# A change to a kernel

A Trainium2 kernel in raw Bass. Each change is traced through the code before it is run; then its result is given, and at the end why.

## The kernel

This version passes the check below. Parts that the changes do not touch are left out, as marked.

~~~python
import itertools
from contextlib import ExitStack
import concourse.bass as bass
from concourse import mybir
P = 128
F32 = mybir.dt.float32
F32R = mybir.dt.float32r
BF16 = mybir.dt.bfloat16
I32 = mybir.dt.int32
U32 = mybir.dt.uint32
U16 = mybir.dt.uint16
ALU = mybir.AluOpType
ACT = mybir.ActivationFunctionType
AX = mybir.AxisListType.X
# ... lines 15 to 20 left out
WIN = 6
RUN = 2
def rgat(nc, x, src, dst, etype, W1, q1, k1, b1, W2, q2, k2, b2, out):
    N, F = x.shape
    E = src.shape[0]
    R = W1.shape[0]
    H = q1.shape[1]
    HD = F // H
    KT = F // P
    NT = (N + P - 1) // P
    NP = NT * P
    U1 = 2 * R * NT
    TAIL = N - (NT - 1) * P
    RS = R * NT
    HP = H // 2
    QC = 2 * R * H
    QC2 = 2 * R
    HC = F // 2 + QC2
    HF = F // 2
    EP = 80
    EC = E // EP
# ... lines 42 to 47 stand in the diff
    XB = 2 * (HD + 1)
    DH = NP // 2
    DT = NT // 2
    XO = 8
    XW = 2 * (F + XO)
    CUTS = [(128, 128, 128, 128), (128, 128, 128), (128, 128, 98)]
    NPART = len(CUTS)
    NS = [len(c) for c in CUTS]
    M0 = [0] + list(itertools.accumulate(NS))
    STARTS = [0] + list(itertools.accumulate(c for cuts in CUTS for c in cuts))
    SUBS = [[(STARTS[M0[g] + i], STARTS[M0[g] + i + 1]) for i in range(NS[g])] for g in range(NPART)]
# ... lines 59 to 65 stand in the diff
    LASTU = [max(u for u, (b, t) in enumerate(UNITS) if b == b_) for b_ in range(2 * R)]
    QKB = 3
    UNITS1 = [(b, t) for b in range(2 * R) for t in range(NT)]
    code_d = nc.dram_tensor("code_d", [E + PADL], F32).ap()
    xr_d = nc.dram_tensor("xr_d", [RS, 2, P, XB], F32).ap()
    xr2_d = nc.dram_tensor("xr2_d", [RS, P, 2, F + XO], F32).ap()
    ab_d = nc.dram_tensor("ab_d", [QC, NP], F32).ap()
    ab2_d = nc.dram_tensor("ab2_d", [QC2, NP], F32).ap()
    with ExitStack() as ctx:
        def sb(name, shape, dt=F32):
            return ctx.enter_context(nc.sbuf_tensor(name, shape, dt))
        def sem(name):
            return ctx.enter_context(nc.semaphore(name))
        Ct = sb("Ct", [P, RS, NP], U16)
        xT_at = nc.sbuf_base
        xflat = sb("xT", [P, NT // 2 * XW])[:, 0:KT * NP]
        xT = xflat.rearrange("p (k s) -> p k s", k=KT)
        xTt = xflat.rearrange("p (t k s) -> p t k s", t=NT, k=KT)
        ident = sb("ident", [P, P])
# ... lines 85 to 94 left out
        onesf = sb("onesf", [P, XO])
# ... lines 96 to 113 left out
        small = sb("small", [P, 64])
        smalli = sb("smalli", [P, 8], U32)
        ps = [ctx.enter_context(nc.psum_tensor(f"ps{i}", [P, 512], F32)) for i in range(8)]
        def cut(at, n):
            assert at + n <= ARENA, (at, n)
            return ar[:, at:at + n]
        WS = KT * F
        wslot = [cut(i * WS, WS).rearrange("p (k f) -> p k f", k=KT) for i in range(2)]
        pos = [2 * WS]
        def take(n):
            pos[0] += n
            return cut(pos[0] - n, n)
        NE = 2 * RUN * SW
        NB = max(NE, EC)
        rowb_at = pos[0]
        dsti, srci, eti = (take(EC).bitcast(I32) for _ in range(3))
        rowb = cut(rowb_at, 2 * EC).rearrange("p (s c) -> p s c", s=2)
        code = take(EC)
        tmpf = take(EC)
        runb = take(2 * RUNL).rearrange("p (s c) -> p s c", s=2)
# ... lines 134 to 142 stand in the diff
        ohs = [oh_s[:, i, :] for i in range(NOH)]
        ohm_s = take(NOH * WM // 2).bitcast(BF16).rearrange("p (n m) -> p n m", n=NOH)
        ohm = [ohm_s[:, i, :] for i in range(NOH)]
        x_sb = Ct[:, :, :].rearrange("p a b -> p (a b)")[:, 0:2 * NT * F].bitcast(F32).rearrange("p (t f) -> p t f", t=NT)
        wqs = take(F)
        B0_AT = ARENA - KT * (HF + QC)
        assert pos[0] <= B0_AT, (pos[0], B0_AT)
        w_b0 = cut(B0_AT, KT * (HF + QC)).rearrange("p (k c) -> p k c", k=KT)
        wqk1 = w_b0[:, :, HF:HF + QC]
        pos[0] = 2 * WS
        NCN = 4
        Mk = [take(H * NP).rearrange("p (h d) -> p h d", h=H) for _ in range(2)]
        cneg = [take(NP // 2).bitcast(BF16) for _ in range(NCN)]
# ... lines 156 to 212 left out
        g2 = [take(PART), cut(AT_ROW, PART)]
        assert pos[0] <= AT_W
        pos[0] = AT_A1
        NSUB = max(NS)
        st6 = take(NSUB * 12).rearrange("p (t s) -> p t s", t=NSUB)
        mv = small[:, 40:40 + NSUB * 2].rearrange("p (t s) -> p t s", t=NSUB)
        xres = [cut(AT_STG + i * F, F) for i in range(4)] + [b1b] + [misc[:, i * F:(i + 1) * F] for i in range(2)]
        NXR = len(xres)
        assert AT_STG + 4 * F <= AT_RAW
# ... lines 222 to 225 left out
        NX2 = len(x2ring)
        def x2_slot(s):
            return s % NX2, s // NX2 + 1
        LOADS = list(range(NPART * RS))
        AFTER = {s - NX2: s for s in LOADS[NX2:]}
# ... lines 231 to 237 stand in the diff
        xb_ready o_norm x_rest w2_hi_ready w2_ready xt_hi_ready xt_lo_ready
        dot col_sum col_hi col_lo mk2_mask mk2_step mk2_tr mk2_red row_in""".split()
        S = {n: sem(n) for n in names}
        w_in = [sem(f"w_in{i}") for i in range(2)]
        w_first = [sem(f"w_first{i}") for i in range(R)]
# ... lines 243 to 252 left out
        def layer(H, qv, wqk, qk, ks, mk, mx, ab, C, abd, n):
# ... lines 254 to 269 left out
        MAX2 = {u: min(RS, 3 * (u - QK_AT) // 2) for u in range(QK_AT, NU)}
# ... lines 271 to 273 left out
        ROWS_AT, STAT_AT, BIAS_AT = 1, 3, 24
        TILE_BANKS = ((0, 1), (2, 7), (4, 5), (6, 3))
        TILE_PAIR = [(0, 1, 2, 3), (0, 1, 2), (3, 0, 1)]
        DEV_AT, SCALE_AT, NORM_AT, STORE_AT = 18, 19, 21, 23
        NG1 = 4
# ... lines 279 to 293 stand in the diff
                {54: (0, 10)}]
        MKB = (6, 7, 0, 1)
        RED_AT = 3
        AB1_AT = 55
        HT_AT = [0, 3, 6]
        HT_OUT_AT = [4, 7, 9]
        XG = 4
        NB_X = 3 * KT
        XBK = (0, 1, 3)
        def bank1(g, i):
            return ps[(DT * g + i) % 8]
# ... lines 305 to 307 left out
        def unit1_bank(u):
            return ps[2 + u % NB1]
# ... lines 310 to 333 left out
        def _(sp):
            for t, a in ((dsti, dst), (srci, src), (eti, etype)):
                sp.dma_start(t[0:EP, :], a.rearrange("(p c) -> p c", p=EP)).then_inc(S["edges_in"], 16)
            sp.dma_start(qv1[:, :, 0:H], q1.rearrange("(k p) h -> p k h", p=P), allow_slow_non_contiguous=True).then_inc(S["qv_in"], 16)
            sp.dma_start(qv1[:, :, H:2 * H], k1.rearrange("(k p) h -> p k h", p=P), allow_slow_non_contiguous=True).then_inc(S["qv_in"], 16)
# ... lines 339 to 345 left out
            def load_w(n):
                if n >= 2:
                    sp.wait_ge(*used(n - 2))
                sp.dma_start(weights(n), W1[n % R].rearrange("(k p) f -> p k f", p=P)).then_inc(w_in[n % 2], 16)
            def load_w2(b):
                if b >= 2:
                    sp.wait_ge(S["t_done"], U1 + LASTU[b - 2] + 1)
                w = W2[b // 2].rearrange("(k p) f -> p k f", p=P)[:, :, (b % 2) * HF:(b % 2 + 1) * HF]
                sp.dma_start(w2_raw[b % 2][:, :, 0:HF], w).then_inc(w2_in[b % 2], 16)
            def load_raw(c):
                r, b, k0 = c // (2 * CPH), c // CPH % 2, c % CPH * KR
                if c >= NRAW:
                    sp.wait_ge(S["dot"], 2 * KR * (c - NRAW + 1))
# ... lines 359 to 366 stand in the diff
                sp.dma_start(lay.abd[:, :], lay.rows[0:lay.C, :]).then_inc(S["ab_out"], 16)
                sp.wait_ge(S["ab_out"], 16 * (lay.n + 1))
            def load_ab1(g, r):
                hp, dh = group1(g)
                c = r * 8 + hp * 4
# ... lines 372 to 386 left out
            for i in range(NS1):
                sp.wait_ge(xr_out[i], 16 * U1 // NS1)
            sp.dma_start(b1b[:, :], b1.rearrange("(a f) -> a f", a=1).broadcast_to([P, F])).then_inc(S["bias_in"], 16)
            for a in range(2):
                sp.dma_start(xr2_d[:, :, a, F:F + XO].rearrange("n p c -> p n c"), onesf[:, :].unsqueeze(1).broadcast_to([P, RS, XO])).then_inc(S["wide_out"], 16)
            for g in range(NG1):
                hp, dh = group1(g)
                for r in range(R):
                    with sp.Fori(0 if g or r else 1, NT // NX) as j:
                        for i in range(NX):
                            sp.wait_ge(S["a_used"], j * NX + ((g * R + r) * NT + i + 1))
                            sp.dma_start(xring[i], xr_d[bass.ds(j * NX + (r * NT + i), 1), hp].squeeze(0)).then_inc(xr_in[i], 16)
# ... lines 399 to 408 left out
            def load_x2(s):
                i, use = x2_slot(s)
                if s in FIRST:
                    sp.wait_ge(S["t_done"], U1 + LASTU[4] + 2 + min(NT - 1, ((i // 2 + 1) * XW - 1) // F))
# ... lines 413 to 423 left out
                sp.dma_start(x2ring[i][:, :].bitcast(F32).rearrange("p (a f) -> p a f", a=2), xr2_d[s % RS]).then_inc(x2_in[i], 16)
            sp.wait_ge(S["e_ready"], NST)
            sp.dma_start(qrow[0], q2.rearrange("f h -> h f").broadcast_to([P, F])).then_inc(S["row_in"], 16)
            for u, (b, t) in enumerate(UNITS):
# ... lines 428 to 431 left out
                sp.wait_ge(S["t_evac"], U1 + u + 1)
                n = b // 2 * NT + t
                sp.dma_start(xr2_d[n][:, :, b % 2 * HF:(b % 2 + 1) * HF], stg2[u % NSTG].bitcast(F32)).then_inc(x2_out[u % NSTG], 16)
# ... lines 435 to 447 left out
            sp.wait_ge(S["mk2_step"], RS)
# ... lines 449 to 457 left out
            for s in range(NPART * RS):
# ... lines 459 to 467 left out
                if j >= NT and j % NT == 0 and g < LAST:
                    sp.wait_ge(S["e_ready"], NST + g * RS + j)
                    load_ab2(g + 1, j // NT - 1)
                if j == 0 and g:
                    sp.wait_ge(S["e_ready"], NST + g * RS)
# ... lines 473 to 478 left out
        @block.gpsimd
        def _(pool):
            nc.gpsimd.memset(ident[:, :], 0.0).then_inc(S["pool_ready"], 1)
            pool.wait_ge(S["pool_ready"], 1)
# ... lines 483 to 489 stand in the diff
            nc.gpsimd.iota(i_m[:, :], [[1, WM]], base=0, channel_multiplier=0, **io).then_inc(S["consts"], 1)
            nc.gpsimd.iota(i_s[:, :], [[1, P]], base=0, channel_multiplier=0, **io).then_inc(S["consts"], 1)
            nc.gpsimd.memset(zm[:, :], 0.0).then_inc(S["consts"], 1)
# ... lines 493 to 504 stand in the diff
        @block.scalar
        def _(act):
            copy = ACT.Copy
            act.wait_ge(S["code_ready"], 1)
            act.dma_start(code_d[0:E].rearrange("(p c) -> p c", p=EP), code[0:EP, :]).then_inc(S["code_out"], 16)
            act.dma_start(code_d[E:E + PADL].rearrange("(a c) -> a c", a=1), f1[0:1, 0:PADL]).then_inc(S["code_out"], 16)
            def wq_out(i):
                r, kt = i // KT, i % KT
                if kt == KT - 1:
                    act.wait_ge(S["wq_done"], i + 1)
                    for b in range(2):
                        last = nc.scalar.activation(wqs[0:2 * H, b * HF:(b + 1) * HF], ps[6 + b][0:2 * H, 0:HF], copy)
                    last.then_inc(S["wqs_ready"], 1)
                if kt == 1 and r:
                    wq_columns(r - 1)
            def wq_columns(r):
                act.wait_ge(S["wq_tr"], r + 1)
                o = wqk1.rearrange("p k (a r h) -> p r k a h", a=2, r=R)[:, r]
                nc.scalar.activation(o, ps[7][:, HF:HF + KT * 2 * H].rearrange("p (k a h) -> p k a h", k=KT, a=2), copy).then_inc(S["wq_ready"], 1)
            def wt_out(i):
                act.wait_ge(S["wt_tr"], i + 1)
                if i >= 2:
                    act.wait_ge(S["wq_done"], i - 1)
                for b in range(2):
                    last = nc.scalar.activation(WT[i % 2][:, b * HF:(b + 1) * HF], ps[wt_bank(i) + b][:, 0:HF], copy)
                last.then_inc(S["wt_ready"], 1)
            def transform_out(u):
# ... lines 532 to 539 left out
                if b == 0:
                    nc.scalar.activation(qk1t[:, t, :], v[:, HF:HF + QC], copy)
                    nc.scalar.activation(ks1[:, t, :], v[:, HF + QC // 2:HF + QC], copy, scale=SLOPE).then_inc(S["qk_ready"], 1)
                nc.scalar.activation(o, v[:, 0:HF].rearrange("p (h c) -> p h c", h=2), copy).then_inc(S["t_evac"], 1)
            def mask1(i):
# ... lines 545 to 547 left out
                if i >= NCN:
                    act.wait_ge(S["mk_step"], (i - NCN + 1) * H)
                nc.scalar.activation(cneg[i % NCN], Ct[:, i, :], copy, bias=-BIG, scale=2 * BIG).then_inc(S["mk_cneg"], 1)
            for i in range(KT):
                wt_out(i)
                if i >= 2:
                    wq_out(i - 2)
            n = 0
            for t0 in range(0, NT, XG):
                for kt in range(KT):
                    w = min(XG, NT - t0) * P
# ... lines 559 to 579 stand in the diff
            def ab_rows(lay):
                act.wait_ge(S["ab_tr"], lay.n + 1)
                for b in range(3):
# ... lines 583 to 591 stand in the diff
                act.wait_ge(S["a_used"], step + 1)
                act.wait_ge(S["e2_free"], step + 1)
                for h in range(2):
                    col = r * H + hp * 2 + h
                    nc.scalar.activation(weights1(g, r, t)[:, h, :], abr[:, r, h, :], ACT.Exp, bias=qk1t[:, t, col + R * H:col + R * H + 1])
                    last = nc.scalar.activation(e2[t % 2][:, h, :], abr[:, r, 2 + h, :], ACT.Exp, bias=ks1[:, t, col:col + 1])
                last.then_inc(S["e_ready"], 1)
            for _, kind, i in sorted(events):
                if kind == 0 and i >= U1 - 2:
                    if i == U1 - 2:
                        act.wait_ge(ab_in[0], 16)
                    exp_step(0, 0, i - U1 + 2)
# ... lines 604 to 606 left out
            def ht_out(g, c):
# ... lines 608 to 611 left out
                nc.scalar.activation(xTt[:, dh * DT + 4, hp * 3 + c, :], b[:, 0:P], copy, bias=-1.0).then_inc(S["ht_ready"], 1)
# ... lines 613 to 615 left out
            for g in range(NG1):
                hp, dh = group1(g)
                for r in range(R):
                    act.wait_ge(ab_in[r], 16 * (g + 1))
                    for t in range(NT):
                        if g == 0 and r == 0 and t == 2:
                            act.wait_ge(S["t_done"], U1)
# ... lines 623 to 628 left out
            def w2_upper(b, i):
                act.wait_ge(w2_in[b % 2], 16 * (b // 2 + 1))
                if b >= 2:
                    act.wait_ge(S["t_done"], U1 + LASTU[b - 2] + 1)
                if b == 1:
                    act.wait_ge(S["a_used"], RING + NST)
                nc.scalar.activation(w2_hi[b % 2][:, 3 * i:3 * i + 3, 0:HF], w2_raw[b % 2][:, 3 * i:3 * i + 3, 0:HF], copy).then_inc(S["w2_hi_ready"], 1)
            def xt_upper(t):
# ... lines 637 to 646 left out
                nc.scalar.activation(xt_hi[:, t], xTt[:, t], copy).then_inc(S["xt_hi_ready"], 1)
            def unit_out(u):
                b, t = UNITS[u]
                act.wait_ge(S["t_done"], U1 + u + 1)
                if b == QKB:
                    nc.scalar.activation(qk2t[:, t, :], unit_bank(u)[:, HF:HC], copy).then_inc(S["qk2_ready"], 1)
# ... lines 653 to 656 left out
                nc.scalar.activation(stg2[u % NSTG][:, 0, :], unit_bank(u)[:, 0:HF], copy).then_inc(S["x2_hi_ready"], 1)
# ... lines 658 to 660 left out
            def mask2(i):
# ... lines 662 to 664 left out
                nc.scalar.activation(cneg2[i % NM2], Ct[:, r * NT + t, :], copy, bias=-BIG, scale=2 * BIG).then_inc(S["mk2_mask"], 1)
# ... lines 666 to 687 left out
            def upper(n):
# ... lines 689 to 692 left out
                nc.scalar.activation(g_hi[n % NG][:, 0:d1 - d0], g1[n % NG][:, 0:d1 - d0], copy).then_inc(S["ah_ready"], 1)
            masks = 0
            for u in range(2, NU):
# ... lines 696 to 702 left out
                if u == COL_AT:
                    act.wait_ge(S["col_sum"], 1)
                    nc.scalar.activation(w2_hi[1][:, :, HF:HC], w2p[:, 2], copy).then_inc(S["col_hi"], 1)
# ... lines 706 to 738 left out
            upper(NPART * RS - 1)
# ... lines 740 to 745 left out
        def _(pe):
            mm = nc.tensor.matmul
            pe.wait_ge(S["consts"], 8)
            def wt_transposes(i):
                r, kt = i // KT, i % KT
                if r == 0:
                    pe.wait_ge(w_first[kt // 2], 16)
                elif kt == 0:
                    pe.wait_ge(*landed(r))
# ... lines 755 to 761 stand in the diff
                                               weights(r)[:, kt, ft * P:(ft + 1) * P], ident[:, :])
                last.then_inc(S["wt_tr"], 1)
            def wq_product(i):
                r, kt = i // KT, i % KT
                pe.wait_ge(S["wt_ready"], i + 1)
                if i == 0:
                    pe.wait_ge(S["qv_in"], 32)
                if r and kt == 0:
                    pe.wait_ge(S["wqs_ready"], r)
                if r and kt == 3:
                    pe.wait_ge(S["wq_ready"], r)
                for ft in range(KT):
                    last = mm(ps[6 + kt // 3][0:2 * H, kt % 3 * P:(kt % 3 + 1) * P], qv1[:, ft, :], WT[i % 2][:, ft * P:(ft + 1) * P],
                              start=ft == 0, stop=ft == KT - 1)
                last.then_inc(S["wq_done"], 1)
                if r and kt == 1:
                    wq_transposes(r - 1)
            def wq_transposes(r):
                pe.wait_ge(S["wqs_ready"], r + 1)
                for kt in range(KT):
                    last = nc.tensor.transpose(ps[7][:, HF + kt * 2 * H:HF + (kt + 1) * 2 * H], wqs[0:2 * H, kt * P:(kt + 1) * P], ident[0:2 * H, 0:2 * H])
                last.then_inc(S["wq_tr"], 1)
            def unit1_step(u, kt):
                b, t = UNITS1[u]
                if kt == 0:
                    if u == 0:
                        pe.wait_ge(S["b0_in"], 16)
                        pe.wait_ge(S["wq_ready"], R)
                        pe.wait_ge(S["wt_ready"], R * KT)
# ... lines 791 to 799 left out
            def unit(u):
# ... lines 801 to 812 left out
                if u >= NB2:
                    pe.wait_ge(S["t_evac"], U1 + u - NB2 + 1)
                for kt in range(KT):
                    if u == AB2_AT and kt == KT // 2:
                        ab_transposes(L2)
                    for n, (a, v) in enumerate(((xt_hi, w2_hi), (xt_hi, w2_lo), (xt_lo, w2_hi))):
                        last = mm(unit_bank(u)[:, 0:w], a[:, t, kt, :], v[b % 2][:, kt, 0:w], start=kt == 0 and n == 0, stop=kt == KT - 1 and n == 2)
                last.then_inc(S["t_done"], 1)
            for i in range(KT):
# ... lines 822 to 828 stand in the diff
                    wq_product(i - 2)
            pe.wait_ge(S["row_ready"], 1)
            n = 0
            for t0 in range(0, NT, XG):
                if t0 == 0:
# ... lines 834 to 845 stand in the diff
                        pe.wait_ge(S["xt_ready"], n - 2)
                    for t in range(t0, min(t0 + XG, NT)):
# ... lines 848 to 878 stand in the diff
                with pe.Fori(0, NW) as w:
                    pe.wait_ge(S["fb_free"], w + 1)
                    mm(ps[0][:, 0:WM], zm[:, 0:P], zm[:, 0:WM], start=True, stop=False, skip_group_check=True)
                    with pe.Fori(0, EC // 4) as j:
                        pe.wait_ge(S["fb_built"], w * (EC // 4) + j + 1)
                        for t in range(4):
                            last = mm(ps[0][:, 0:WM], ohs[t][0:EP, :], ohm[t][0:EP, :], start=False, stop=True, skip_group_check=True)
                        last.then_inc(S["fb_used"], 1)
                    last = mm(ps[0][:, 0:WM], zm[:, 0:P], zm[:, 0:WM], start=False, stop=True, skip_group_check=True)
                    last.then_inc(S["fb_done"], 1)
                pe.wait_ge(S["fb_evac"], NW)
            def mk_transpose(u, t):
                i = u * NT + t
                if t == 0:
                    pe.wait_ge(S["mk_step"], (u + 1) * NT * H)
                if i >= 4:
                    pe.wait_ge(S["mk_red"], i - 3)
                for c in range(H):
                    last = nc.tensor.transpose(ps[MKB[i % 4]][:, c * P:(c + 1) * P], Mk[u % 2][:, c, t * P:(t + 1) * P], ident[:, :])
                last.then_inc(S["mk_tr"], 1)
            def mk2_transpose(t):
                if t == 0:
                    pe.wait_ge(S["mk2_step"], RS)
                if t >= 4:
                    pe.wait_ge(S["mk2_red"], t - 3)
                for r in range(R):
                    last = nc.tensor.transpose(ps[MKB2[t % 4]][:, r * P:(r + 1) * P], Mk2[:, r, t * P:(t + 1) * P], ident[:, :])
                last.then_inc(S["mk2_tr"], 1)
            def ab_transposes(lay):
                pe.wait_ge(S["ab_ready"], lay.n + 1)
# ... lines 909 to 915 stand in the diff
                if u == AB1_AT:
                    ab_transposes(L1)
                for kt in range(KT):
                    unit1_step(u, kt)
            def h_transposes(g, c):
# ... lines 921 to 924 left out
                for t in range(DT):
                    last = nc.tensor.transpose((a, b)[t // 4][:, (t % 4) * P:(t % 4 + 1) * P], hst[:, t, c * P:(c + 1) * P], ident[:, :])
                last.then_inc(S["h_tr"], 1)
            pe.sem_inc(S["a_used"], RING)
            pe.wait_ge(S["ab_rows"], 1)
            pe.wait_ge(S["t_evac"], U1 - 1)
            for g in range(NG1):
                if g == 1:
                    pe.wait_ge(S["t_evac"], U1)
                if g >= 2:
                    pe.wait_ge(S["ht_ready"], 3 * (g - 1))
                def step(r, t, tiles):
                    if tiles[0] == 0:
                        pe.wait_ge(S["a_ready"], g * RS + r * NT + t + 1)
                        pe.wait_ge(xr_in[t % NX], 16 * ((g * RS + r * NT + t) // NX + 1))
# ... lines 940 to 967 left out
            for g in range(NPART):
                for j in range(RS):
# ... lines 970 to 974 left out
                    for i, (d0, d1) in enumerate(SUBS[g]):
                        c, k = d0 - PARTS[g][0], d1 - d0
                        banks = tile_banks(g, i)
                        if n == 0:
                            pe.wait_ge(S["t_evac"], U1 + max([u + 1 for u in range(NU - NB2, NU) if BANK2[u % NB2] in TILE_BANKS[i]] + [0]))
# ... lines 980 to 993 left out
        def _(dve):
            V = nc.vector
            links = [0]
            def link(ins):
                links[0] += 1
                ins.then_inc(S["chain"], 1)
                dve.wait_ge(S["chain"], links[0])
            V.memset(x_sb[:, NT - 1, :], 0.0).then_inc(S["x_zero"], 1)
            V.memset(f1[0:1, 0:PADL], float(2047 * CODE_DST)).then_inc(S["chain"], 1)
            links[0] += 1
            dve.wait_ge(S["edges_in"], 48)
            link(V.scalar_tensor_tensor(tmpf[0:EP, :], eti[0:EP, :], float(CODE_TYPE), srci[0:EP, :], ALU.mult, ALU.add))
            link(V.scalar_tensor_tensor(code[0:EP, :], dsti[0:EP, :], float(CODE_DST), tmpf[0:EP, :], ALU.mult, ALU.add))
            dve.sem_inc(S["code_ready"], 1)
            dve.wait_ge(S["consts"], 8)
            link(V.tensor_scalar(wrow, wrow, float(WIN * CODE_DST), None, ALU.mult))
# ... lines 1010 to 1027 stand in the diff
                V.tensor_scalar(column, column, float(WIN), None, ALU.mult).then_inc(S["chain"], 1)
                V.tensor_scalar(t0, codes, 13, None, ALU.logical_shift_right).then_inc(S["chain"], 1)
# ... lines 1030 to 1036 stand in the diff
            V.scalar_tensor_tensor(mcode, f1, 1.0, wid, ALU.add, ALU.add).then_inc(S["chain"], 1)
# ... lines 1038 to 1056 stand in the diff
                                           codes[:, col:col + 4 * RUN, :].unsqueeze(2).broadcast_to([P, 4 * RUN, w // 2, 2]), ALU.is_equal)
                last.then_inc(S["oh"], 1)
            dve.wait_ge(S["c_ready"], NW // 2 + 2)
            dve.wait_ge(S["flag_ready"], 1)
            held = dve.value_load(smalli[0:1, 4:5], min_val=0, max_val=E)
            with dve.If(held < E):
                before = links[0]
                nat, nat0, nat1 = (v.bitcast(I32)[0:EP, 0:EC] for v in (edi_, u0_, u1_))
                link(V.tensor_copy(nat, code[0:EP, :]))
                unpack(nat, f1_[0:EP, 0:EC], slo_[0:EP, 0:EC], nat0, nat1)
                link(V.tensor_copy(f0_[0:EP, 0:EC], nat0))
                fits = u1_[0:EP, 0:EC]
                dve.sem_inc(S["fb_used"], 1)
                with dve.Fori(0, NW) as w:
                    dve.sem_inc(S["fb_free"], 1)
                    V.tensor_scalar(wid_[0:EP, 0:EC], f0_[0:EP, 0:EC], float(CODE_DST), wrow[0:EP, bass.ds(w, 1)], ALU.mult, ALU.subtract).then_inc(S["fb_c"], 1)
                    dve.wait_ge(S["fb_c"], w * 5 + 1)
                    V.scalar_tensor_tensor(mcode_[0:EP, 0:EC], wid_[0:EP, 0:EC], 1.0 / CODE_DST, f1_[0:EP, 0:EC], ALU.mult, ALU.add).then_inc(S["fb_c"], 1)
                    V.tensor_scalar(fits, wid_[0:EP, 0:EC], 0.0, None, ALU.is_ge).then_inc(S["fb_c"], 1)
                    dve.wait_ge(S["fb_c"], w * 5 + 3)
                    V.scalar_tensor_tensor(wid_[0:EP, 0:EC], wid_[0:EP, 0:EC], float(WIN * CODE_DST), fits, ALU.is_lt, ALU.mult).then_inc(S["fb_c"], 1)
                    dve.wait_ge(S["fb_c"], w * 5 + 4)
                    V.scalar_tensor_tensor(mcode_[0:EP, 0:EC], mcode_[0:EP, 0:EC], 1.0, wid_[0:EP, 0:EC], ALU.add, ALU.mult).then_inc(S["fb_c"], 1)
                    with dve.Fori(0, EC // 4) as j:
                        dve.wait_ge(S["fb_c"], w * 5 + 5)
                        dve.wait_ge(S["fb_used"], w * (EC // 4) + j + 1)
# ... lines 1083 to 1087 left out
                    V.tensor_copy(Ct[:, :, bass.ds(w * WIN, WIN)], ps[0][:, 0:WM].rearrange("p (a b) -> p a b", b=WIN)).then_inc(S["fb_evac"], 1)
                    dve.wait_ge(S["fb_evac"], w + 1)
                fb_links = links[0] - before
            with dve.Else():
                dve.sem_inc(S["chain"], fb_links)
            def maxima(r):
                m = Mk[r % 2]
                for t in range(NT):
# ... lines 1096 to 1099 left out
                    for h in range(H):
# ... lines 1101 to 1103 left out
                        else:
                            dve.wait_ge(S["mk_step"], (i - 1) * H + h + 1)
# ... lines 1106 to 1110 left out
            def reduce1(u, t):
                i = u * NT + t
                dve.wait_ge(S["mk_tr"], i + 1)
                V.reduce_max(mk1[:, t, u, :], ps[MKB[i % 4]][:, 0:H * P].rearrange("p (c s) -> p c s", c=H), AX).then_inc(S["mk_red"], 1)
            def reduce2(t):
                dve.wait_ge(S["mk2_tr"], t + 1)
                V.reduce_max(mk2[:, t, :, 0], ps[MKB2[t % 4]][:, 0:R * P].rearrange("p (c s) -> p c s", c=R), AX).then_inc(S["mk2_red"], 1)
            def shifts(lay):
                dve.wait_ge(*((S["mk_red"], R * NT) if lay is L1 else (S["mk2_red"], NT)))
# ... lines 1120 to 1138 left out
            dve.wait_ge(S["c_ready"], NW // 2 + 2)
            V.memset(Ct[:, :, NW * WIN:NP], 0).then_inc(S["ct_final"], 1)
# ... lines 1141 to 1145 left out
            dve.sem_inc(S["e2_free"], 2)
            def attention1(g, r, t):
# ... lines 1148 to 1155 left out
                V.scalar_tensor_tensor(a, a, 1.0, cc.broadcast_to([P, 2, DH]), ALU.min, ALU.mult).then_inc(S["a_ready"], 1)
            def rows1(g):
                hp, dh = group1(g)
                dve.wait_ge(S["a_used"], RING + (g + 1) * RS)
# ... lines 1160 to 1176 left out
            def elu(g):
                dve.wait_ge(S["h_exp"], g + 1)
                V.scalar_tensor_tensor(hst, hst, 0.0, hmn, ALU.max, ALU.add).then_inc(S["h_ready"], 1)
# ... lines 1180 to 1192 left out
            def w2_lower(b, i):
                o = slice(3 * i, 3 * i + 3)
                dve.wait_ge(S["w2_hi_ready"], 2 * b + i + 1)
                V.tensor_tensor(w2_lo[b % 2][:, o, 0:HF], w2_raw[b % 2][:, o, 0:HF], w2_hi[b % 2][:, o, 0:HF], ALU.subtract).then_inc(S["w2_ready"], 1)
# ... lines 1197 to 1199 left out
            def x2_lower(u):
                dve.wait_ge(S["x2_hi_ready"], u + 1)
                V.tensor_tensor(stg2[u % NSTG][:, 1, :], unit_bank(u)[:, 0:HF], stg2[u % NSTG][:, 0, :], ALU.subtract).then_inc(S["t_evac"], 1)
            def dots(c):
                r, b, k0 = c // (2 * CPH), c // CPH % 2, c % CPH * KR
                dve.wait_ge(raw_in[c % NRAW], 16 * (c // NRAW + 1))
                for kt in range(KR):
                    for v in range(2):
# ... lines 1208 to 1210 left out
                        V.scalar_tensor_tensor(ps[1 + v][:, 0:HF], raw2[c % NRAW][:, kt, :], 1.0, qrow[v][:, b * HF:(b + 1) * HF], ALU.mult, ALU.mult,
                                               accum_out=w2p[:, b, k0 + kt, v * R + r:v * R + r + 1]).then_inc(S["dot"], 1)
# ... lines 1213 to 1223 left out
            def attention2(g, j):
# ... lines 1225 to 1229 left out
                V.scalar_tensor_tensor(v, v, 1.0, Ct[:, j, d0:d1], ALU.min, ALU.mult).then_inc(S["am_ready"], 1)
# ... lines 1231 to 1253 left out
            for c in range(3):
                o = slice(c * P, (c + 1) * P)
                dve.wait_ge(S["h_exp"], NG1 + c)
                V.scalar_tensor_tensor(hst[:, :, o], hst[:, :, o], 0.0, hmn[:, :, o], ALU.max, ALU.add).then_inc(S["h_ready"], 1)
# ... lines 1258 to 1260 left out
            for u in range(2, NU):
# ... lines 1262 to 1271 left out
                if u == COL_AT:
                    dve.wait_ge(S["dot"], 2 * KR * NDOT)
                    V.tensor_tensor(w2p[:, 2], w2p[:, 0], w2p[:, 1], ALU.add).then_inc(S["col_sum"], 1)
                    dve.wait_ge(S["col_sum"], 1)
                    dve.wait_ge(S["col_hi"], 1)
                    V.tensor_tensor(w2_lo[1][:, :, HF:HC], w2p[:, 2], w2_hi[1][:, :, HF:HC], ALU.subtract).then_inc(S["col_lo"], 1)
# ... lines 1278 to 1289 left out
            def bias2(g, i):
# ... lines 1291 to 1296 left out
                V.tensor_tensor(o, o, b2b[0:k, :], ALU.add).then_inc(S["xb_ready"], 1)
            def rows2(g, i):
# ... lines 1299 to 1303 left out
                else:
                    dve.wait_ge(S["a_used"], RING + NST + (g + 1) * RS)
# ... lines 1306 to 1312 left out
            def statistics(g, i):
# ... lines 1314 to 1319 left out
                V.tensor_scalar(mv[0:k, i, 1:2], mv[0:k, i, 1:2], LN_EPS, None, ALU.add).then_inc(S["o_var"], 1)
            def scales(g, i0, i1):
                dve.wait_ge(S["o_std"], M0[g] + i1)
                link(V.reciprocal(mv[:, i0:i1, 1], mv[:, i0:i1, 1]))
                V.scalar_tensor_tensor(mv[:, i0:i1, 0], mv[:, i0:i1, 0], -1.0, mv[:, i0:i1, 1], ALU.mult, ALU.mult).then_inc(S["o_norm"], i1 - i0)
# ... lines 1325 to 1362 left out
~~~

## The check

Each version is built for the chip and then run in the instruction-level simulator with its race detector on. The run must end, and the outputs must be finite and agree with the reference within bounds. A version can fail by a data race, a semaphore race, a deadlock, NaN or inf, wrong values, a read of memory that it has not written, or a refusal by the build. The simulator fills memory that was never written with NaN and refuses most reads of bytes that still belong to an earlier tile.

## Change 1, to the kernel above

~~~diff
--- before.py
+++ after.py
@@ -42,6 +42,7 @@
     NW = -(-N // (4 * WIN)) * 4
     SW = NW // 2
     QUADS = NW // 4
+    SG = -(-SW // 16) * 16
     WM = RS * WIN
     RUNL = RUN * P
     PADL = RUNL
@@ -59,7 +60,7 @@
     PARTS = [(s[0][0], s[-1][1]) for s in SUBS]
     PART = max(d1 - d0 for d0, d1 in PARTS)
     assert STARTS[-1] == N
-    assert EP * EC == E and R == 3 and H == 4 and WM * 2 <= 512 and NW <= 2 * P and NW * WIN <= NP and HD * 2 == HF
+    assert EP * EC == E and R == 3 and H == 4 and WM * 2 <= 512 and SG <= P and NW * WIN <= NP and HD * 2 == HF
     UNITS = [(b, t) for t0 in (0, DT) for b in range(2) for t in range(t0, t0 + DT)] + [(b, t) for b in range(2, 2 * R) for t in range(NT)]
     NU = len(UNITS)
     FIRSTU = [min(u for u, (b, t) in enumerate(UNITS) if b == b_) for b_ in range(2 * R)]
@@ -134,9 +135,9 @@
         edi_, u0_, u1_, f0_, f1_, wid_, slo_, mcode_ = (take(NB) for _ in range(8))
         edi, u0, u1 = (v[:, 0:NE].bitcast(I32) for v in (edi_, u0_, u1_))
         f0, f1, wid, slo, mcode = (v[:, 0:NE] for v in (f0_, f1_, wid_, slo_, mcode_))
-        wrow = take(NW)
-        G = take(NW)
-        slo_2 = edi.bitcast(BF16).rearrange("p (n a) -> p n a", a=2)
+        wrow = take(SW + SG)
+        G = take(SW + SG)
+        slo_2 = cut(rowb_at, NE).bitcast(BF16).rearrange("p (n a) -> p n a", a=2)
         mcode_2 = u0.bitcast(BF16).rearrange("p (n a) -> p n a", a=2)
         NOH = 8 * RUN
         oh_s = take(NOH * P // 2).bitcast(BF16).rearrange("p (n s) -> p n s", n=NOH)
@@ -231,7 +232,7 @@
         FIRST = [s for s in LOADS if s not in AFTER.values()]
         BANK2 = (4, 5, 6, 3)
         names = """wqs_ready wq_tr edi_ready wide_out ct_final b0_in x2_hi_ready am_ready ah_ready o_done edges_in x_in qv_in bias_in consts x_zero code_ready code_out ranks row_ready rows_in
-        off_ready runs_in run_tr flag_sum flag_tot flag_ready x_tr xt_ready wt_tr wt_ready wq_done wq_ready
+        slo_ready slo_cast off_ready runs_in run_tr flag_sum flag_tot flag_ready x_tr xt_ready wt_tr wt_ready wq_done wq_ready
         qk_ready qk2_ready oh c_done c_ready fb_built fb_used fb_done fb_free fb_c fb_evac t_done t_evac
         ones_in mk_step mk_cneg mk_tr mk_red ab_ready ab_tr ab_rows ab_out e_ready e2_free a_ready a_used
         h_sum o_sum h_lin h_exp h_ready h_tr ht_ready o_var o_std o_ready o_out chain pool_ready
@@ -279,15 +280,13 @@
         NST = NG1 * RS
         RING = NX
         PAIRS = NW // 2
-        PRE = 8
-        WT_AT = {5 * (i - PRE): i for i in range(PRE, R * KT)}
-        WQ_AT = {p + 2: i for p, i in WT_AT.items()}
-        WQ_AT.update({i: PRE - 2 + i for i in range(2)})
-        T_AT = max(WT_AT) + 4
-        NK0 = NT * KT
+        NL = 12
+        NK0 = NL * KT
+        RUNS_AT = 11
+        FLAG_AT = 1
+        CAST_AT = RUNS_AT + 3
         def steps0(pair):
-            n = PAIRS - T_AT
-            return range(max(0, NK0 * (pair - T_AT) // n), max(0, NK0 * (pair + 1 - T_AT) // n))
+            return range(max(0, NK0 * pair // PAIRS), max(0, NK0 * (pair + 1) // PAIRS))
         MASK_LAG, UNIT_T, TILE_T = 2, 42, 66
         MK_U = [{28: (0, 2), 29: (2, 4), 32: (4, 6), 34: (6, 8), 35: (8, 10)},
                 {42: (0, 2), 43: (2, 4), 47: (4, 6), 49: (6, 8), 51: (8, 10)},
@@ -359,8 +358,9 @@
                 w = W2[r].rearrange("(k p) f -> p k f", p=P)[:, k0:k0 + KR, b * HF:(b + 1) * HF]
                 sp.dma_start(raw2[c % NRAW], w).then_inc(raw_in[c % NRAW], 16)
             load_w(1)
+            load_w(2)
             sp.dma_start(w_b0[:, :, 0:HF], W1[0].rearrange("(k p) f -> p k f", p=P)[:, :, 0:HF]).then_inc(S["b0_in"], 16)
-            for n in range(2, 5):
+            for n in range(3, 5):
                 load_w(n)
             def ab_store(lay):
                 sp.wait_ge(S["ab_rows"], lay.n + 1)
@@ -483,7 +483,7 @@
             io = dict(allow_small_or_imprecise_dtypes=True)
             nc.gpsimd.affine_select(out=ident[:, :], in_=ident[:, :], compare_op=ALU.not_equal, fill=1.0,
                                     base=0, pattern=[[-1, P]], channel_multiplier=1).then_inc(S["consts"], 1)
-            nc.gpsimd.iota(wrow, [[1, NW]], base=0, channel_multiplier=0, **io).then_inc(S["consts"], 1)
+            nc.gpsimd.iota(wrow, [[1, SW + SG]], base=0, channel_multiplier=0, **io).then_inc(S["consts"], 1)
             nc.gpsimd.iota(small[:, 0:2], [[SW, 2]], base=0, channel_multiplier=1, **io).then_inc(S["consts"], 1)
             nc.gpsimd.memset(onesf[:, :], 1.0).then_inc(S["consts"], 1)
             nc.gpsimd.iota(wid, [[SW, 2], [0, RUN], [1, SW]], base=0, channel_multiplier=0, **io).then_inc(S["consts"], 1)
@@ -493,12 +493,12 @@
             pool.wait_ge(S["code_out"], 32)
             pool.wait_ge(S["row_ready"], 1)
             for s in range(2):
-                nc.gpsimd.indirect_dma_start(rowb[0:SW, s, :], None, code_d[0:E].rearrange("(p c) -> p c", c=EC),
-                                             bass.IndirectOffsetOnAxis(smalli[0:SW, s:s + 1], 0)).then_inc(S["rows_in"], 16)
+                nc.gpsimd.indirect_dma_start(rowb[0:SG, s, :], None, code_d[0:E].rearrange("(p c) -> p c", c=EC),
+                                             bass.IndirectOffsetOnAxis(smalli[0:SG, s:s + 1], 0)).then_inc(S["rows_in"], 16)
             pool.wait_ge(S["off_ready"], 1)
             for s in range(2):
-                nc.gpsimd.indirect_dma_start(runb[0:SW, s, :], None, code_d.rearrange("(e a) -> e a", a=1),
-                                             bass.IndirectOffsetOnAxis(smalli[0:SW, 2 + s:3 + s], 0)).then_inc(S["runs_in"], 16)
+                nc.gpsimd.indirect_dma_start(runb[0:SG, s, :], None, code_d.rearrange("(e a) -> e a", a=1),
+                                             bass.IndirectOffsetOnAxis(smalli[0:SG, 2 + s:3 + s], 0)).then_inc(S["runs_in"], 16)
             pool.wait_ge(S["wq_done"], R * KT)
             for s in range(NS1):
                 nc.gpsimd.memset(stg1[s].rearrange("p (h c) -> p h c", h=2)[:, :, HD], 1.0).then_inc(S["ones_in"], 1)
@@ -559,21 +559,28 @@
                     act.wait_ge(S["x_tr"], n + 1)
                     nc.scalar.activation(xT[:, kt, t0 * P:t0 * P + w], ps[XBK[n % 3]][:, 0:w], copy).then_inc(S["xt_ready"], 1)
                     n += 1
-            for i in range(KT, PRE):
+                if t0 == 0:
+                    wq_out(KT - 2)
+                    wq_out(KT - 1)
+            for i in range(KT, R * KT):
                 wt_out(i)
-                wq_out(i - 2)
+                if i >= KT + 2:
+                    wq_out(i - 2)
+                if i == CAST_AT:
+                    act.wait_ge(S["slo_ready"], 1)
+                    for a in range(2):
+                        last = nc.scalar.activation(slo_2[:, :, a].rearrange("p (s w t) -> p s t w", s=2, t=RUN),
+                                                    slo.rearrange("p (s t w) -> p s t w", s=2, t=RUN), copy)
+                    last.then_inc(S["slo_cast"], 1)
+            for i in range(R * KT - 2, R * KT):
+                wq_out(i)
+            wq_columns(R - 1)
             act.sem_inc(S["c_ready"], 2)
             for pair in range(PAIRS):
                 act.wait_ge(S["c_done"], pair + 3)
                 d = 2 * pair * WIN
                 nc.scalar.activation(Ct[:, :, d:d + 2 * WIN].rearrange("p a (c b) -> p a c b", c=2),
                                      ps[pair % 2][:, 0:2 * WM].rearrange("p (c a b) -> p a c b", c=2, b=WIN), copy).then_inc(S["c_ready"], 1)
-                if pair - 1 in WT_AT:
-                    wt_out(WT_AT[pair - 1])
-                if pair - 1 in WQ_AT:
-                    wq_out(WQ_AT[pair - 1])
-                if pair - 1 == max(WQ_AT) + 1:
-                    wq_columns(R - 1)
                 for n in steps0(pair - 1):
                     if n % KT == KT - 1:
                         transform_out(n // KT)
@@ -583,9 +590,9 @@
                     w = min(512, NP - 512 * b)
                     last = nc.scalar.activation(lay.rows[0:lay.C, b * 512:b * 512 + w], ps[lay.ab_banks[b]][0:lay.C, 0:w], copy)
                 last.then_inc(S["ab_rows"], 1)
-            for u in range(steps0(PAIRS - 2)[-1] // KT + 1 if steps0(PAIRS - 2)[-1] % KT == KT - 1 else steps0(PAIRS - 2)[-1] // KT, NT):
+            for u in range(NK0 * (PAIRS - 1) // PAIRS // KT, NL):
                 transform_out(u)
-            events = [((u - NT + 1) * UNIT_T, 0, u) for u in range(NT, U1)] + [(max(0, i - MASK_LAG) * TILE_T, 1, i) for i in range(RS)]
+            events = [((u - NT + 1) * UNIT_T, 0, u) for u in range(NL, U1)] + [(max(0, i - MASK_LAG) * TILE_T, 1, i) for i in range(RS)]
             def exp_step(g, r, t):
                 step = g * RS + r * NT + t
                 hp = group1(g)[0]
@@ -755,7 +762,6 @@
                 if i >= 2:
                     pe.wait_ge(S["wt_ready"], i - 1)
                 if i == KT + 1:
-                    pe.wait_ge(S["edi_ready"], 1)
                     pe.wait_ge(S["xt_ready"], NB_X)
                 for ft in range(KT):
                     last = nc.tensor.transpose(ps[wt_bank(i) + ft // 3][:, (ft % 3) * P:(ft % 3 + 1) * P],
@@ -822,7 +828,7 @@
                 if i == 2:
                     pe.wait_ge(S["ranks"], 1)
                     for s in range(2):
-                        last = mm(ps[1][0:SW, s:s + 1], G[0:EP, s * SW:(s + 1) * SW], onesf[0:EP, 0:1], start=True, stop=True)
+                        last = mm(ps[1][0:SG, s:s + 1], G[0:EP, s * SW:s * SW + SG], onesf[0:EP, 0:1], start=True, stop=True)
                     last.then_inc(S["ranks"], 1)
                 wt_transposes(i)
                 if i >= 2:
@@ -834,12 +840,6 @@
                     pe.wait_ge(S["x_in"], 16)
                     pe.wait_ge(S["wt_ready"], KT)
                 if t0 == XG:
-                    pe.wait_ge(S["runs_in"], 32)
-                    for s in range(2):
-                        for t in range(RUN):
-                            c = (s * RUN + t) * SW
-                            last = nc.tensor.transpose(ps[2][:, c:c + SW], runb[0:SW, s, t * P:(t + 1) * P], ident[0:SW, 0:SW])
-                    last.then_inc(S["run_tr"], 1)
                     pe.wait_ge(S["x_rest"], 32)
                 for kt in range(KT):
                     if n >= 3:
@@ -848,31 +848,41 @@
                         last = nc.tensor.transpose(ps[XBK[n % 3]][:, (t - t0) * P:(t - t0 + 1) * P], x_sb[:, t, kt * P:(kt + 1) * P], ident[:, :])
                     last.then_inc(S["x_tr"], 1)
                     n += 1
-            for i in range(KT, PRE):
+                    if t0 == 0 and kt in (1, 3):
+                        wq_product(KT - 2 + kt // 2)
+            for i in range(KT, R * KT):
+                if i == RUNS_AT:
+                    pe.wait_ge(S["runs_in"], 32)
+                    pe.wait_ge(S["xt_ready"], NB_X)
+                    for s in range(2):
+                        for t in range(RUN):
+                            c = (s * RUN + t) * SW
+                            last = nc.tensor.transpose(ps[0][:, c:c + SW], runb[0:SW, s, t * P:(t + 1) * P], ident[0:SW, 0:SW])
+                    last.then_inc(S["run_tr"], 1)
                 wt_transposes(i)
-                wq_product(i - 2)
-            pe.wait_ge(S["xt_ready"], NB_X)
-            pe.wait_ge(S["flag_sum"], 1)
-            mm(ps[1][0:1, 0:1], small[:, 8:9], onesf[:, 0:1], start=True, stop=True).then_inc(S["flag_tot"], 1)
+                if i >= KT + 2:
+                    wq_product(i - 2)
+            for i in range(R * KT - 2, R * KT):
+                wq_product(i)
+            wq_transposes(R - 1)
             pe.sem_inc(S["c_done"], 2)
-            pe.wait_ge(S["flag_ready"], 1)
             for pair in range(PAIRS):
                 h = pair % 2
                 pe.wait_ge(S["oh"], pair // 2 + 1)
                 pe.wait_ge(S["c_ready"], pair + 1)
+                if pair == 0:
+                    pe.wait_ge(S["edi_ready"], 1)
                 for c in range(2):
                     for t in range(RUN):
                         n = (pair % 4 * 2 + c) * RUN + t
                         last = mm(ps[h][:, c * WM:(c + 1) * WM], ohs[n], ohm[n], start=t == 0, stop=t == RUN - 1)
                 last.then_inc(S["c_done"], 1)
-                if pair in WT_AT:
-                    wt_transposes(WT_AT[pair])
-                if pair in WQ_AT:
-                    wq_product(WQ_AT[pair])
-                if pair == max(WQ_AT) + 1:
-                    wq_transposes(R - 1)
+                if pair == FLAG_AT:
+                    pe.wait_ge(S["flag_sum"], 1)
+                    mm(ps[6][0:1, 511:512], small[:, 8:9], onesf[:, 0:1], start=True, stop=True).then_inc(S["flag_tot"], 1)
                 for n in steps0(pair):
                     unit1_step(n // KT, n % KT)
+            pe.wait_ge(S["flag_ready"], 1)
             held = pe.value_load(smalli[0:1, 4:5], min_val=0, max_val=E)
             with pe.If(held < E):
                 pe.wait_ge(S["c_ready"], NW // 2 + 2)
@@ -909,7 +919,7 @@
                 for t in range(NT):
                     last = nc.tensor.transpose(ps[lay.ab_banks[t // 4]][0:lay.C, (t % 4) * P:(t % 4 + 1) * P], lay.ab[:, t, :], ident[:, :])
                 last.then_inc(S["ab_tr"], 1)
-            for u in range(NT, U1):
+            for u in range(NL, U1):
                 for r in range(R):
                     for t in range(*MK_U[r].get(u, (0, 0))):
                         mk_transpose(r, t)
@@ -1010,18 +1020,20 @@
             link(V.tensor_scalar(small[:, 2:4], small[:, 0:2], float(WIN * CODE_DST), None, ALU.mult))
             V.tensor_scalar(G[0:EP, :], wrow[0:EP, :], code[0:EP, 0:1], None, ALU.is_gt).then_inc(S["ranks"], 1)
             dve.wait_ge(S["ranks"], 2)
-            link(V.tensor_scalar(small[0:SW, 4:6], ps[1][0:SW, 0:2], -1.0, 0.0, ALU.add, ALU.max))
-            V.tensor_copy(smalli[0:SW, 0:2], small[0:SW, 4:6]).then_inc(S["row_ready"], 1)
+            link(V.tensor_scalar(small[0:SG, 4:6], ps[1][0:SG, 0:2], -1.0, 0.0, ALU.add, ALU.max))
+            V.tensor_copy(smalli[0:SG, 0:2], small[0:SG, 4:6]).then_inc(S["row_ready"], 1)
             dve.wait_ge(S["rows_in"], 32)
             for s in range(2):
-                link(V.tensor_scalar(tmpf[0:SW, :], rowb[0:SW, s, :], small[0:SW, 2 + s:3 + s], 0.0, ALU.is_lt, ALU.add,
-                                     accum_out=small[0:SW, 6 + s:7 + s]))
-            link(V.scalar_tensor_tensor(small[0:SW, 10:12], small[0:SW, 4:6], float(EC), small[0:SW, 6:8], ALU.mult, ALU.add))
-            link(V.tensor_scalar(small[0:SW, 10:12], small[0:SW, 10:12], float(E - 1), None, ALU.min))
-            V.tensor_copy(smalli[0:SW, 2:4], small[0:SW, 10:12]).then_inc(S["off_ready"], 1)
+                link(V.tensor_scalar(tmpf[0:SG, :], rowb[0:SG, s, :], small[0:SG, 2 + s:3 + s], 0.0, ALU.is_lt, ALU.add,
+                                     accum_out=small[0:SG, 6 + s:7 + s]))
+            link(V.scalar_tensor_tensor(small[0:SG, 10:12], small[0:SG, 4:6], float(EC), small[0:SG, 6:8], ALU.mult, ALU.add))
+            link(V.tensor_scalar(small[0:SG, 10:12], small[0:SG, 10:12], float(E - 1), None, ALU.min))
+            V.tensor_copy(smalli[0:SG, 2:4], small[0:SG, 10:12]).then_inc(S["off_ready"], 1)
             def unpack(codes, column, source, t0, t1):
                 link(V.tensor_scalar(t0, codes, P - 1, None, ALU.bitwise_and))
                 link(V.tensor_copy(source, t0))
+                if codes is edi:
+                    dve.sem_inc(S["slo_ready"], 1)
                 link(V.tensor_scalar(t0, codes, 7, 63, ALU.logical_shift_right, ALU.bitwise_and))
                 link(V.tensor_scalar(t1, codes, 11, 3, ALU.logical_shift_right, ALU.bitwise_and))
                 link(V.scalar_tensor_tensor(column, t1, float(NT - 16), t0, ALU.mult, ALU.add))
@@ -1030,7 +1042,7 @@
                 links[0] += 2
                 dve.wait_ge(S["chain"], links[0])
             dve.wait_ge(S["run_tr"], 1)
-            link(V.tensor_copy(edi, ps[2][:, 0:NE]))
+            link(V.tensor_copy(edi, ps[0][:, 0:NE]))
             dve.sem_inc(S["edi_ready"], 1)
             unpack(edi, f1, slo, u0, u1)
             link(V.scalar_tensor_tensor(wid, wid, -float(WIN), u0, ALU.mult, ALU.add))
@@ -1038,19 +1050,21 @@
             V.tensor_scalar(f0, wid, 0.0, None, ALU.is_ge).then_inc(S["chain"], 1)
             links[0] += 2
             dve.wait_ge(S["chain"], links[0])
-            link(V.scalar_tensor_tensor(f0, wid, float(WIN), f0, ALU.is_lt, ALU.mult))
+            link(V.scalar_tensor_tensor(f0, wid, float(WIN), f0, ALU.is_lt, ALU.mult, accum_out=small[:, 8:9]))
+            dve.sem_inc(S["flag_sum"], 1)
             link(V.tensor_tensor(mcode, mcode, f0, ALU.mult))
             link(V.tensor_scalar(mcode, mcode, -1.0, None, ALU.add))
-            for o, v in ((slo_2, slo), (mcode_2, mcode)):
-                for a in range(2):
-                    last = V.tensor_copy(o[:, :, a].rearrange("p (s w t) -> p s t w", s=2, t=RUN), v.rearrange("p (s t w) -> p s t w", s=2, t=RUN))
-                link(last)
-            V.reduce_sum(small[:, 8:9], f0, AX).then_inc(S["flag_sum"], 1)
-            dve.wait_ge(S["flag_tot"], 1)
-            V.tensor_copy(smalli[0:1, 4:5], ps[1][0:1, 0:1]).then_inc(S["flag_ready"], 1)
+            for a in range(2):
+                last = V.tensor_copy(mcode_2[:, :, a].rearrange("p (s w t) -> p s t w", s=2, t=RUN), mcode.rearrange("p (s t w) -> p s t w", s=2, t=RUN))
+            link(last)
+            dve.wait_ge(S["slo_cast"], 1)
             for quad in range(QUADS):
                 h, col = quad % 2, quad * 4 * RUN
-                dve.wait_ge(S["c_done"], max(1, 2 * quad))
+                if quad >= 2:
+                    dve.wait_ge(S["c_done"], 2 * quad)
+                if quad == 2:
+                    dve.wait_ge(S["flag_tot"], 1)
+                    V.tensor_copy(smalli[0:1, 4:5], ps[6][0:1, 511:512]).then_inc(S["flag_ready"], 1)
                 for o, w, iota, codes in ((oh_s, P, i_s, slo_2), (ohm_s, WM, i_m, mcode_2)):
                     last = V.tensor_tensor(o[:, h * 4 * RUN:(h + 1) * 4 * RUN, :].rearrange("p n (b a) -> p n b a", a=2),
                                            iota[:, :].rearrange("p (b a) -> p b a", a=2).unsqueeze(1).broadcast_to([P, 4 * RUN, w // 2, 2]),
~~~

### Trace

1. Hunks in order.
- `SG` is added; the assert becomes `SG <= P`.
- `wrow`, `G` grow to SW+SG; `slo_2` moves from `edi` to `cut(rowb_at, NE)`.
- Semaphores `slo_ready`, `slo_cast` are added.
- The WT_AT/WQ_AT/PRE schedule is replaced by NL=12, RUNS_AT=11, FLAG_AT=1, CAST_AT=14.
- SP issues `load_w(2)` before the b0 load.
- Pool iota widens; indirect DMAs take SG rows.
- ACT runs all `wt_out`/`wq_out` before the pairs and casts slo.
- PE drops an `edi_ready` wait, computes ranks over SG, moves run transposes to `ps[0]`, the flag matmul to `ps[6]` column 511, and the `flag_ready` wait after the pairs.
- Units from NL follow the pairs.
- DVE uses SG rows, reads `ps[0]`, folds the flag sum into `accum_out`, and copies the flag at quad 2.

2. Numbers. CUTS sums to 1250, so N=1250, NT=10, NP=1280; HD*2 == HF with H=4. The `3 * i` slices over two halves and `hp * 3 + c` give KT=6, F=768. NW=212, SW=106, QUADS=53, PAIRS=106, SG=112, NE=424, WM=180.

3. Does any SG slice overrun? `G[0:EP, s*SW:s*SW+SG]` at s=1 is 106:218, and G is 218 wide; the iota fills all 218 of `wrow`. `small[:, 2:4]` is computed on all 128 partitions. PE writes `ps[1][0:112, 0:2]` and DVE reads those 112. Rank is 0..79 after `max 0`, a legal row. The start is clipped to E-1, and code_d has E+256 elements, so a 256-element read ends at E+255. Rows 106..111 are gathered but never transposed (`runb[0:SW]`). Space grows by 12 words; B0_AT's slack is not printed, and the assert's total cannot be formed.

4. `slo_2` on rowb: 424 words from rowb_at. The readers of rowb are the two DVE `is_lt` instructions, each linked, before `off_ready`. ACT writes after `slo_ready`, which follows `run_tr`, hence the gathers and those reads. Might it reach `code`? That starts at rowb_at+3*EC, so it does if EC < 142. E is not printed, but two 128-code runs per six-node window suggest a much larger EC, and code is re-read only in the fallback. `edi` is no longer overwritten by a cast; `mcode_2` on u0 is written after u0's last read in `wid`. `if codes is edi` is false for `nat`, so `slo_ready` rises once.

5. Is the cast ordered? The `sem_inc(S["slo_ready"])` follows `link(V.tensor_copy(source, t0))`, so slo has landed. DVE waits `slo_cast` before quad 0. The bf16 output and fp32 SBUF input are legal for ScalarE, and 0..127 is exact in bf16. The second activation carries the increment, and the ScalarE queue is strict FIFO per the Trainium skill's PSUM page.

6. PE/ACT weights, run by hand. PE: transposes 0..5 with products 0..3; products 4 and 5 at x kt=1 and 3; transposes 6, 7 with no product; i=8..17 gives products 6..15; then 16, 17. Every product occurs once. ACT: `wt_out(5)` needs wq_done 4, met. `wq_out(5)`, after six x copies, needs wq_done 6; PE issues product 5 after x group 3, whose own wait is xt_ready 1, so no cycle. `wt_out(7)` needs 6, `wt_out(8)` needs 7, which product 6 at i=8 supplies after transpose 8. `wq_product(9)` needs wq_ready 1, from ACT i=9, ahead of PE i=11.

7. Middle: PE i=11 waits runs_in 32. Pool issues those gathers on off_ready before its `wq_done` wait, and DVE reaches off_ready with row_ready and rows_in behind it. ACT i=14 waits slo_ready, from DVE after run_tr at PE i=11. PE i=16 waits wt_ready 15, which `wt_out(14)` gave before the cast. No cycle. End: product 17 gives wq_done 18, `wq_out(17)` gives wqs_ready 3, `wq_transposes(2)` gives wq_tr 3, and `wq_columns(2)` gives wq_ready 3. Its bank 7 rewrite follows wq_ready 2 and wqs_ready 3.

8. Bank 0: x groups use banks 0, 1, 3; PE waits xt_ready 18 before the run transposes. DVE reads `ps[0][:, 0:424]`, inside 512 columns, then raises edi_ready; pair 0 waits for that before writing bank 0. `wt_bank` is not printed. The old waits at i==KT+1 (bank 2 drained, x banks drained) fit banks 2,3 for odd i, and ranks in bank 1 sit among early transposes; bank 0 then has no transpose user. Dropping `edi_ready` there matches runs leaving bank 2.

9. Flag: `accum_out=small[:, 8:9]` adds the final f0 values, the same form as `dots`, and is linked before flag_sum. The matmul hits bank 6 column 511. ACT's last bank 6 read precedes wqs_ready 3, awaited in `wq_transposes(2)`. Could a unit share bank 6? NB1 is not printed; steps0(1) is range(0,1), so unit 0 is in bank 2. Unit 4 starts at step 24, about pair 35. DVE copies the flag before quad 2's `oh` increment, and PE pair 4 waits oh 3; that orders any later bank 6 user.

10. Quad waits: quads 0, 1 fill untouched halves. Quad q≥2 waits c_done 2q = 2 + pairs 0..2q-3, exactly the pairs reading that half. At quad 2, c_done 4 needs pairs 0 and 1, whose oh values come from quad 0; PE then does the flag matmul unprompted. Pair 2 needs oh 2, from quad 1. Last quad 52 waits 104. PE's value_load waits flag_ready, as does DVE's.

11. steps0: PE's pair 105 covers range(71,72), finishing unit 11. ACT's last call, steps0(104), is range(70,71); remaining units start at 71//6=11, so transform_out(11) closes 12. Both later loops start at NL. Units 10, 11 need W1[0]'s upper half, load_w(3), issued once slot 1 is released by r=1; `used` and the b=1 wait are not printed, but SP waits only on early progress of the other engines. c_ready ends at 2+106=108, as `NW // 2 + 2` asks.

12. `load_w(2)` waits `used(0)` before b0. PE needs b0 only at unit 0, well after r=0's transposes, so SP cannot block it. Slot 0 order stays 0, 2, 4 and slot 1 stays 1, 3.

13. No fault was found. The riskiest new access is the run transposes into bank 0, closed by `pe.wait_ge(S["xt_ready"], NB_X)` and by `edi_ready` at pair 0. Remaining doubt lies in unprinted overlays near rowb and in the arena's slack. The forecast is that the check passes.

Verdict before the run: it passes the check (chance of passing: 82 in 100).

### Result

The version passed the check. It also gave the right result on a Trainium2 chip.

## Why change 1 passed

A near version failed with a data race:

~~~text
PsumBankConflict: PSUM bank conflict (core 0): Activation READ(ps5) and the earlier PE WRITE(ps5) both use PSUM bank 5, partitions 0-31, and nothing orders them: the earlier instruction is PE instruction #807 and engine Activation is only synchronized with PE instructions through #797.
Prior Instruction I-4839 :  PE Matmult out=[dt.float32@ps5_set:[[512, 128], [1, 384]]] in=[dt.float32@arena_set+7296:[[22456, 128], [1, 384]], dt.float32@xT_set+3968:[[7760, 128], [1, 128]]] start_tensor_calc=False stop_tensor_calc=False tile_size=(128, 128) tile_position=(0, 0) 
[cut]
~~~

From that version to this one:

~~~diff
--- before.py
+++ after.py
@@ -920,5 +920,5 @@
                     last = nc.tensor.transpose(ps[lay.ab_banks[t // 4]][0:lay.C, (t % 4) * P:(t % 4 + 1) * P], lay.ab[:, t, :], ident[:, :])
                 last.then_inc(S["ab_tr"], 1)
-            for u in range(NT, U1):
+            for u in range(NL, U1):
                 for r in range(R):
                     for t in range(*MK_U[r].get(u, (0, 0))):
~~~

The easiest place to break the order is the handover from the units run beside the pairs to the PE loop after them. `NL = 12` gives 72 steps. `steps0(105)` is range(71, 72), so units 0 to 11 are already complete on PE. `for u in range(NL, U1):` then starts at 12, as the ACT events do, so each unit has one product and one `t_done`.

The near version has `range(NT, U1)` with NT=10, which runs units 10 and 11 again. The message fits this. With WS=4608, arena offset 7296 is slot 1, kt=3, second half. xT offset 3968 is kt=3, t=1. Both belong to unit 11, and `ps[2 + u % NB1]` gives ps5 if NB1, not printed, is 4. At six matmuls a unit, #807 is the repeat's kt=3 and #797 the last matmul of the first unit 11. The ACT read is therefore likely unit 11's own evacuation, ordered only behind the first pass. Any bank-reuse wait for the repeat's index would ask for an old, already met value.

The rule, from the message and the PSUM skill page: two engines may not use one bank and quadrant unordered. The page gives `PSUM_COLLISION` on the chip; the near version was not run there.

The trace in hindsight. The forecast was right. Step 11 decided it: it counted 72 steps, unit 11 finished at pair 105, and saw that "Both later loops start at NL".

Step 9's "about pair 35" for step 24 is loose: 72*36//106 = 24 and 72*37//106 = 25, so it is pair 36. Step 10's "exactly the pairs reading that half" is false from quad 3 on: pairs 0..2q-3 then cover both halves, and the last readers of that half are pairs 2q-4 and 2q-3. The wait is still sufficient. Its "unprompted" is false too: PE has `pe.wait_ge(S["flag_sum"], 1)`, met earlier by DVE.

Step 8 rested on the unprinted `wt_bank`, step 3 on the unprinted arena slack, step 4 on a guess that EC is at least 142. The pass settles the slack and shows no fault from the other two in the run made.

To carry over. When the split point between an interleaved schedule and the loop that follows it moves, check that the producer's and the consumer's later loops both start at the new point, since a repeated unit rewrites its PSUM bank and raises its semaphore again behind waits that are already met.
